# A change to a kernel

A Trainium2 kernel in raw Bass. Each change is traced through the code before it is run; then its result is given, and at the end why.

## The reference

~~~python
import numpy as np
import jax
import jax.numpy as jnp
def _softmax(x, axis=-1):
    return jax.nn.softmax(x, axis=axis)
def _gelu(x):
    return jax.nn.gelu(x, approximate=True)
def _silu(x):
    return jax.nn.silu(x)
def _sigmoid(x):
    return jax.nn.sigmoid(x)
def _layernorm(x, axis=-1, eps=1e-05):
    m = jnp.mean(x, axis=axis, keepdims=True)
    v = jnp.var(x, axis=axis, keepdims=True)
    return (x - m) / jnp.sqrt(v + eps)
def _scatter_add(tgt, idx, src, axis=0):
    return tgt.at[idx].add(src)
def _segment_sum(src, seg, n):
    return jax.ops.segment_sum(src, seg, n)
kernel_name = 'mk_adj_resnorm_d1_adj_r2_8a946d'
def setup_inputs(seed: int=0):
    np.random.seed(seed)
    _w = jnp.asarray
    def _rec_inputs():
        import jax
        import jax.numpy as jnp
        _gk = jax.random.key(seed)
        x = -9.806e-05 + 1 * jax.random.normal(jax.random.fold_in(_gk, 1), (4096, 64), jnp.float32)
        _a = jax.random.bernoulli(jax.random.fold_in(_gk, 2), 0.00195312, (4096, 4096))
        adj = _a.astype(jnp.int32)
        return (x, adj)
    x, adj = _rec_inputs()
    def _L0_gnn_setup():
        import jax, jax.numpy as jnp
        import numpy as np
        N = 4096
        D = 64
        NEG_INF = -9000000000000000.0
        LEAKY_SLOPE = 0.01
        key = jax.random.key(seed)
        k1, k2, k3 = jax.random.split(key, 3)
        h = jax.random.normal(k1, (N, D), dtype=jnp.float32)
        adj = jax.random.randint(k2, (N, N), 0, 2, dtype=jnp.int32)
        bound = float(np.sqrt(6.0 / (2 * D + 1)))
        a = jax.random.uniform(k3, (2 * D, 1), dtype=jnp.float32, minval=-bound, maxval=bound)
        return {'h': h, 'adj': adj, 'a': a}
    _L0_gnn_all = _L0_gnn_setup()
    _L0_gnn_in = {k: v for k, v in _L0_gnn_all.items() if k in ('a',)}
    del _L0_gnn_all
    return {'x': x, 'adj': adj, 'L0_gnn_a': _L0_gnn_in['a']}
def reference(x, adj, L0_gnn_a):
    import jax
    import jax.numpy as jnp
    def _L0_gnn_ref(h, adj, a):
        import jax, jax.numpy as jnp
        import numpy as np
        N = 4096
        D = 64
        NEG_INF = -9000000000000000.0
        LEAKY_SLOPE = 0.01
        a1 = a[:D, 0]
        a2 = a[D:, 0]
        src = h @ a1
        dst = h @ a2
        e = src[:, None] + dst[None, :]
        e = jnp.where(e > 0, e, LEAKY_SLOPE * e)
        e = jnp.where(adj > 0, e, NEG_INF)
        attention = jax.nn.softmax(e, axis=1)
        h_prime = attention @ h
        return h_prime
    x = _layernorm(x + _L0_gnn_ref(x, adj, L0_gnn_a), axis=-1)
    return x
_drawn_inputs = setup_inputs
def setup_inputs(seed=0):
    import zlib
    import numpy as np
    out = dict(_drawn_inputs(seed))
    spreads = {}
    factors = {}
    for name, (base, spread) in spreads.items():
        noise = np.random.default_rng([zlib.crc32(name.encode()), seed]).standard_normal(out[name].shape)
        drawn = base * np.exp(spread * noise) if base else spread * noise
        out[name] = jnp.asarray(drawn.astype(out[name].dtype))
    for name, factor in factors.items():
        out[name] = (out[name] * factor).astype(out[name].dtype)
    return out
~~~

## The kernel

This version passes the check below. Parts that the changes do not touch are left out, as marked.

~~~python
from contextlib import ExitStack
import concourse.bass as bass
from concourse import mybir
import numpy as np
ALU = mybir.AluOpType
ACT = mybir.ActivationFunctionType
AX_X = mybir.AxisListType.X
F32 = mybir.dt.float32
F16 = mybir.dt.float16
BF16 = mybir.dt.bfloat16
FP8 = mybir.dt.float8e4
I32 = mybir.dt.int32
RMAX = bass.bass_isa.ReduceOp.max
P = 128
SLOPE = 0.01
NEG_INF = -9000000000000000.0
EPS = 1e-5
# ... lines 18 to 24 left out
def gat_layernorm(nc, x, adj, a, out):
    N, D = x.shape
    NB = N // P
    T = 4
    C = NB // T
    H = 2
    UW = N // H
    UB = UW // P
    U = T * H
# ... lines 34 to 42 stand in the diff
        def sb(name, shape, dt):
            return ctx.enter_context(nc.sbuf_tensor(name, shape, dt))
        def pb(name, shape, dt):
            return ctx.enter_context(nc.psum_tensor(name, shape, dt))
        def sem(name):
            return ctx.enter_context(nc.semaphore(name))
        CLEANS, THRS, CODES, TURNED = 4, 4, 2, 2
        ring = sb("ring", [P, U, UW], I32)
        clean = sb("clean", [P, CLEANS, UW], BF16)
        thr = sb("thr", [P, THRS, UW], BF16)
        code = sb("code", [P, CODES, UW], BF16)
        turned = sb("turned", [P, TURNED, UW], BF16)
        ident = sb("ident", [P, P], F32)
        ident16 = sb("ident16", [P, P], BF16)
        ident16h = sb("ident16h", [P, P], F16)
        ones = sb("ones", [P, P], F32)
# ... lines 59 to 79 stand in the diff
        top = sb("top", [P, 3], F32)
        bias = sb("bias", [P, 2], F32)
        spread = sb("spread", [P, 4], F32)
        e12 = sb("e12", [P, 2, NB], F32)
        u = sb("u", [P, 3, NB], F32)
        f = sb("f", [P, 2, NB], F32)
        above = sb("above", [P, T, 2 * W], F32)
        both = sb("both", [P, T, 2 * W], F32)
        total = sb("total", [P, T, W], F32)
        empty = sb("empty", [P, T], F32)
        den = sb("den", [P, T], F32)
        rden = sb("rden", [P, T], F32)
        fill = sb("fill", [P, T, D], F32)
        full = sb("full", [P, T, D], F32)
        att = sb("att", [P, T, D], F32)
        z = sb("z", [P, T, D], F32)
        zsum = sb("zsum", [P, T], F32)
        mean = sb("mean", [P, T], F32)
        zc = sb("zc", [P, T, D], F32)
        sq = sb("sq", [P, T, D], F32)
        vsum = sb("vsum", [P, T], F32)
        vmean = sb("vmean", [P, T], F32)
# ... lines 102 to 107 stand in the diff
        gxt = gt[0:D, 0:BANK]
        gen_rep = gt[0:D, BANK:BANK + P]
        gx = att[:, 0, :]
        gy = sq
        pt = pb("pt", [P, 2, 2 * UW // 2], BF16)
# ... lines 113 to 136 stand in the diff
        stats_ready = sem("stats_ready")
        top_ready = sem("top_ready")
        bias_ready = sem("bias_ready")
# ... lines 140 to 147 stand in the diff
        u_ready = sem("u_ready")
        f_ready = sem("f_ready")
        ff_ready = sem("ff_ready")
        tree_step = sem("tree_step")
        tree_ready = sem("tree_ready")
        mean_summed = sem("mean_summed")
        mean_ready = sem("mean_ready")
        unit_loaded = [sem(f"unit_loaded{m}") for m in range(U)]
# ... lines 156 to 162 left out
        sums_taken = sem("sums_taken")
# ... lines 164 to 166 left out
        rows_step = sem("rows_step")
        z_ready = sem("z_ready")
        zsum_ready = sem("zsum_ready")
        sq_ready = sem("sq_ready")
        vsum_ready = sem("vsum_ready")
# ... lines 172 to 178 stand in the diff
        gen_d = sem("gen_d")
        gen_loaded = sem("gen_loaded")
# ... lines 181 to 194 left out
        def unit(c, m):
            return (c, m) if m < U else (c + 1, m - U)
# ... lines 197 to 202 stand in the diff
        @block.sync
# ... lines 204 to 212 stand in the diff
            with sp.Fori(1, C) as c:
                for m in range(U):
# ... lines 215 to 226 stand in the diff
                    sp.dma_start(out.rearrange("(k p) d -> k p d", p=P)[k], gy[:, 3, :]).then_inc(gen_stored, 16)
                    sp.wait_ge(gen_stored, (k + 1) * 16)
                load_tile(0)
                with sp.Fori(0, NB - 1) as k:
# ... lines 231 to 234 left out
        def _(pe):
            def products_wait(c, m):
                pe.wait_ge(turned_ready, at(c, m))
                if m % H == 0:
                    pe.wait_ge(sums_taken, c * T + (m // H + 1))
            def transposes(c, m, then=None):
                c, m = unit(c, m)
                pe.wait_ge(code_ready, at(c, m))
                if at(c, m, 2) is not None:
                    pe.wait_ge(turned_ready, at(c, m, 2))
                for b in range(UB):
                    if then and b == UB - 1:
                        products_wait(*unit(*then))
                    last = nc.tensor.transpose(pt[:, m % 2, b * P:(b + 1) * P],
                                               code[:, m % CODES, b * P:(b + 1) * P], ident16[:, :])
                last.then_inc(transposed, 1)
            def products(c, m):
                t = m // H
                for b in range(UB):
                    blk = (m % H) * UB + b
                    planes = turned[:, m % TURNED, b * P:(b + 1) * P].bitcast(FP8).rearrange("p (i h) -> p h i", h=2)
                    nc.tensor.matmul(acc[:, t, 0:2 * W], planes[:, 1, :],
                                     g[:, 0, blk, :, :].rearrange("p h w -> p (h w)"),
                                     start=(blk == 0), stop=(blk == NB - 1), skip_group_check=True)
                    last = nc.tensor.matmul(acc[:, t, 2 * W:4 * W], planes[:, 0, :],
# ... lines 260 to 290 stand in the diff
            for m in range(U):
                products(C - 1, m)
                if m + 2 < U:
                    transposes(C - 1, m + 2, (C - 1, m + 1))
                elif m + 1 < U:
                    products_wait(C - 1, m + 1)
            with general(pe):
                pe.wait_ge(gen_ready, 1)
                for k in range(N // BANK):
# ... lines 300 to 306 stand in the diff
                    nc.tensor.matmul(early_bank(T + 2), gen_rep[:, :], gxt[:, :], start=True, stop=True)\
                        .then_inc(gen_xt, 1)
                pe.wait_ge(gen_d, 2 * (N // BANK))
                with pe.Fori(0, NB) as k:
                    pe.wait_ge(gen_weights, k + 1)
                    for h in range(4):
                        if h >= 1:
# ... lines 314 to 324 stand in the diff
        def _(act):
            with nc.allow_non_contiguous_dma(reason="256 bytes of a"):
                act.dma_start(a_cols[0:D, :], a_col).then_inc(a_loaded, 16)
            with nc.allow_non_contiguous_dma(reason="256 bytes of a"):
                act.dma_start(a_cols[D:P, :], a_col).then_inc(a_loaded, 16)
            act.dma_start(a_rows[:, :, :], a_row.to_broadcast([P, 2, D])).then_inc(a_loaded, 16)
            def clean_adj(c, m):
# ... lines 332 to 335 left out
                nc.scalar.activation(clean[:, m % CLEANS, :], ring[:, m, :], ACT.Relu).then_inc(clean_ready, 1)
            def turn(c, m):
                act.wait_ge(transposed, at(c, m))
                if at(c, m, TURNED) is not None:
# ... lines 340 to 376 stand in the diff
            with general(act):
                with act.Fori(0, NB) as k:
                    act.wait_ge(gen_masked, k + 1)
                    nc.scalar.activation(ge, ge, ACT.Exp, bias=gv[:, 2:3], scale=1.0,
                                         accum_out=gv[:, 3:4]).then_inc(gen_weights, 1)
                    act.wait_ge(gen_var, k + 1)
# ... lines 383 to 389 stand in the diff
                                   ALU.mult))
            rows = slice(c * T, (c + 1) * T) if isinstance(c, int) else bass.ds(c * T, T)
            ops.tensor_tensor(z[:, :, :], att[:, :, :], xs[:, rows, 0:D], ALU.add).then_inc(z_ready, 1)
        def centre(eng, ops, c, link):
            eng.wait_ge(zsum_ready, c + 1)
            link(ops.tensor_tensor(mean[:, :], zsum[:, :], inv_d[:, :], ALU.mult))
            link(ops.tensor_tensor(zc[:, :, :], z[:, :, :], mean[:, :].unsqueeze(2).to_broadcast([P, T, D]),
                                   ALU.subtract))
            ops.tensor_tensor(sq[:, :, :], zc[:, :, :], zc[:, :, :], ALU.mult).then_inc(sq_ready, 1)
        ROWS_STEPS = 8
        @block.vector
        def _(dve):
            def threshold(c, m):
                c, m = unit(c, m)
                if at(c, m, THRS) is not None:
                    dve.wait_ge(code_ready, at(c, m, THRS))
                nc.vector.tensor_scalar(thr[:, m % THRS, :], d_all[:, (m % H) * UW:(m % H + 1) * UW],
                                        ns[:, tile(c, m // H)], BELOW, ALU.is_gt, ALU.max).then_inc(thr_ready, 1)
            def combine(c, m):
                dve.wait_ge(thr_ready, at(c, m))
                dve.wait_ge(clean_ready, at(c, m))
                if at(c, m, CODES) is not None:
                    dve.wait_ge(transposed, at(c, m, CODES))
                nc.vector.tensor_tensor(code[:, m % CODES, :], clean[:, m % CLEANS, :], thr[:, m % THRS, :],
                                        ALU.min).then_inc(code_ready, 1)
            def take_sums(c, t):
                dve.wait_ge(products_done, at(c, t * H + H - 1))
                if t == 0 and not (isinstance(c, int) and c == 0):
                    dve.wait_ge(total_ready, c)
                nc.vector.tensor_scalar(above[:, t, :], acc[:, t, 0:2 * W], ff[:, 0, tile(c, t)], None,
                                        ALU.mult).then_inc(above_ready, 1)
                dve.wait_ge(above_ready, c * T + (t + 1))
                nc.vector.scalar_tensor_tensor(out=both[:, t, :], in0=acc[:, t, 2 * W:4 * W],
                                               scalar=ff[:, 1, tile(c, t)], in1=above[:, t, :],
                                               op0=ALU.mult, op1=ALU.add).then_inc(sums_taken, 1)
            def recip_den(c):
                dve.wait_ge(total_ready, c + 1)
                nc.vector.tensor_scalar(empty[:, :], total[:, :, D], 0.0, None, ALU.is_equal).then_inc(den_step, 1)
                dve.wait_ge(den_step, c * 2 + 1)
                nc.vector.scalar_tensor_tensor(out=den[:, :], in0=empty[:, :], scalar=float(N), in1=total[:, :, D],
                                               op0=ALU.mult, op1=ALU.add).then_inc(den_step, 1)
                dve.wait_ge(den_step, c * 2 + 2)
                nc.vector.reciprocal(rden[:, :], den[:, :]).then_inc(rden_ready, 1)
            def sum_z(c):
                dve.wait_ge(z_ready, c + 1)
                nc.vector.tensor_reduce(zsum[:, :], z[:, :, :], AX_X, ALU.add).then_inc(zsum_ready, 1)
            def sum_sq(c):
# ... lines 437 to 465 stand in the diff
            nc.vector.tensor_scalar(u[:, 2, :], u[:, 0, :], 0.0, None, ALU.max).then_inc(u_ready, 1)
# ... lines 467 to 494 stand in the diff
                dve.wait_ge(flag_step, 2)
                nc.vector.scalar_tensor_tensor(out=spread[:, 2:3], in0=top[:, 2:3], scalar=MAX_X,
                                               in1=spread[:, 1:2], op0=ALU.is_le,
                                               op1=ALU.mult).then_inc(flag_step, 1)
                dve.wait_ge(flag_step, 3)
                nc.vector.tensor_tensor(spread[:, 3:4], spread[:, 0:1], spread[:, 2:3],
                                        ALU.mult).then_inc(flag_step, 1)
                dve.wait_ge(flag_step, 4)
                nc.vector.tensor_scalar(flag[:, :], spread[:, 3:4], -1.0, 1.0, ALU.mult,
                                        ALU.add).then_inc(flag_ready, 1)
            def chunk(c, first=False, last=False):
                for m in range(U):
                    if not (last and m + 1 == U) and not (first and m == 0):
                        threshold(c, m + 1)
                    if not (first and m < 2):
                        combine(c, m)
                    if m in (0, 2) and not first:
                        take_sums(c - 1, T - 2 + m // 2)
                    if not first:
                        if m == 3:
                            recip_den(c - 1)
                        if m == 5:
                            sum_z(c - 1)
                        if m == 6:
                            sum_sq(c - 1)
                    elif m == 3:
# ... lines 521 to 562 stand in the diff
                for k in range(N // BANK):
                    dve.wait_ge(gen_xt, 2 * k + 1)
                    nc.vector.tensor_copy(gxt, early_bank(T)[0:D, :]).then_inc(gen_d, 1)
                    dve.wait_ge(gen_xt, 2 * k + 2)
                    nc.vector.tensor_copy(d_all[:, k * BANK:(k + 1) * BANK], early_bank(T + 2)).then_inc(gen_d, 1)
                dve.wait_ge(gen_d, 2 * (N // BANK))
                STEPS = 16
                with dve.Fori(0, NB) as k:
                    chain = [0]
                    def glink(ins):
                        chain[0] += 1
                        ins.then_inc(gen_step, 1)
                        dve.wait_ge(gen_step, k * STEPS + chain[0])
                    dve.wait_ge(gen_loaded, (k + 1) * 32)
# ... lines 577 to 601 left out
                    nc.vector.tensor_scalar(gv[:, 7:8], gv[:, 5:6], 1.0 / D, EPS, ALU.mult,
                                            ALU.add).then_inc(gen_var, 1)
                    dve.wait_ge(gen_dev, k + 1)
                    glink(nc.vector.reciprocal(gv[:, 9:10], gv[:, 8:9]))
                    nc.vector.tensor_scalar(gy[:, 3, :], gy[:, 2, :], gv[:, 9:10], None, ALU.mult).then_inc(gen_res, 1)
                    assert chain[0] == STEPS
        @block.gpsimd
# ... lines 609 to 615 stand in the diff
            nc.gpsimd.memset(neg_half[:, :], -0.5).then_inc(consts_ready, 1)
            pool.wait_ge(zeroed, 3)
# ... lines 618 to 636 stand in the diff
                pool.wait_ge(tree_step, steps)
                ins = nc.gpsimd.tensor_tensor(tree[:, 0:half, :], tree[:, 0:half, :], tree[:, half:2 * half, :],
# ... lines 639 to 649 stand in the diff
                link(nc.gpsimd.tensor_tensor(vmean[:, :], vsum[:, :], inv_d[:, :], ALU.mult))
                link(nc.gpsimd.tensor_tensor(var[:, :], vmean[:, :], eps[:, :], ALU.add))
                nc.gpsimd.tensor_tensor(rstd[:, :], var[:, :], neg_half[:, :], ALU.pow).then_inc(rstd_ready, 1)
                pool.wait_ge(rstd_ready, c + 1)
            with pool.Fori(0, C - 1) as c:
                chain = [0]
                def link(ins):
                    chain[0] += 1
                    ins.then_inc(rows_step, 1)
                    pool.wait_ge(rows_step, c * ROWS_STEPS + chain[0])
                pool.wait_ge(sums_taken, c * T + 2 * T)
                nc.gpsimd.tensor_tensor(total[:, :, :], both[:, :, 0:W], both[:, :, W:2 * W],
                                        ALU.add).then_inc(total_ready, 1)
                rows_out(pool, nc.gpsimd, c, link)
                centre(pool, nc.gpsimd, c, link)
# ... lines 665 to 683 stand in the diff
    from concourse import mybir as _mybir
    from concourse.bass_utils import run_bass_kernel_spmd as _run
    nc = _bacc.Bacc("TRN2", target_bir_lowering=False, num_devices=1)
    arrays, args = {}, []
    for name, value in (("x", x), ("adj", adj), ("a", L0_gnn_a)):
# ... lines 689 to 696 left out
~~~

## The check

Each version is built for the chip and then run in the instruction-level simulator with its race detector on. The run must end, and the outputs must be finite and agree with the reference within bounds. A version can fail by a data race, a semaphore race, a deadlock, NaN or inf, wrong values, a read of memory that it has not written, or a refusal by the build. The simulator fills memory that was never written with NaN and refuses most reads of bytes that still belong to an earlier tile.

## Change 1, to the kernel above

~~~diff
--- before.py
+++ after.py
@@ -34,9 +34,11 @@
     W = D + 1
     BANK = 512
     Q = 4
-    x_b = x.rearrange("(b p) d -> p b d", p=P)
-    out_b = out.rearrange("(b p) d -> p b d", p=P)
-    adj_b = adj.rearrange("(b p) j -> b p j", p=P)
+    HALF = NB // 2
+    G = NB // 2
+    x_b = x.rearrange("(g p q) d -> p g q d", p=P, q=2)
+    out_b = out.rearrange("(g p q) d -> p g q d", p=P, q=2)
+    adj_b = adj.rearrange("(g p q) j -> g q p j", p=P, q=2)
     a_row = a.rearrange("(a n) o -> o a n", a=2)
     a_col = a.rearrange("(a n) o -> n (a o)", a=2)
     with ExitStack() as ctx:
@@ -59,21 +61,20 @@
         eps = sb("eps", [P, T], F32)
         inv_d = sb("inv_d", [P, T], F32)
         neg_half = sb("neg_half", [P, T], F32)
-        xs = sb("xs", [P, NB, W], F32)
+        xs = sb("xs", [P, NB, D], F32)
         d_all = sb("d_all", [P, N], F32)
         g = sb("g", [P, 2, NB, 2, W], F16)
         ns = sb("ns", [P, NB], F32)
         ff = sb("ff", [P, 2, NB], F32)
-        mean_row = sb("mean_row", [P, W], F32)
+        mean_row = sb("mean_row", [P, D], F32)
         flag = sb("flag", [P, 1], I32)
         x16 = sb("x16", [P, NB, 2, D], F16)
         xt16 = sb("xt16", [P, N], F16)
         g32 = sb("g32", [P, 2, NB, W], F32)
-        prod = g32[:, :, :, 0:D]
-        tree = sb("tree", [P, NB // 2, W], F32)
+        tree = sb("tree", [P, NB // 2, D], F32)
         a_rows = sb("a_rows", [P, 2, D], F32)
         a_cols = sb("a_cols", [P, 2], F32)
-        a16 = sb("a16", [P, 2], F16)
+        a16 = sb("a16", [P, 2, 2], F16)
         a_rep = sb("a_rep", [P, 2, P], F16)
         sd = sb("sd", [P, 2, NB], F32)
         stats = sb("stats", [P, 3], F32)
@@ -102,6 +103,17 @@
         var = sb("var", [P, T], F32)
         rstd = sb("rstd", [P, T], F32)
         res = sb("res", [P, T, D], F32)
+        last_total = sb("last_total", [P, T, W], F32)
+        last_empty = sb("last_empty", [P, T], F32)
+        last_den = sb("last_den", [P, T], F32)
+        last_rden = sb("last_rden", [P, T], F32)
+        last_full = sb("last_full", [P, T, D], F32)
+        last_z = sb("last_z", [P, T, D], F32)
+        last_stats = sb("last_stats", [P, T, 6], F32)
+        last_mean_var = sb("last_mean_var", [P, T, 2], F32)
+        last_var = sb("last_var", [P, T], F32)
+        last_rstd = sb("last_rstd", [P, T], F32)
+        last_res = sb("last_res", [P, T, D], F32)
         gadj, ge, gt = (ring[:, k * H:(k + 1) * H, :].rearrange("p h w -> p (h w)") for k in range(3))
         ge, gt = ge.bitcast(F32), gt.bitcast(F32)
         gv = sb("gv", [P, 10], F32)
@@ -113,24 +125,22 @@
         acc = pb("acc", [P, T, BANK], F32)
         def words(ap):
             return ap.bitcast(F32)
+        def rows_of(ap, b):
+            return ap[:, (b // 2) * 2 * P:(b // 2 + 1) * 2 * P].rearrange("p (i q) -> p q i", q=2)[:, b % 2, :]
         def early_bank(k):
             return acc[:, k, :] if k < T else pt[:, (k - T) // 2, :].bitcast(F32)[:, (k % 2) * BANK:(k % 2 + 1) * BANK]
         x_loaded = [sem(f"x_loaded{q}") for q in range(Q)]
         a_loaded = sem("a_loaded")
         zeroed = sem("zeroed")
         x_high = sem("x_high")
-        x_low = sem("x_low")
+        x_low = [sem(f"x_low{q}") for q in range(Q)]
         a16_step = sem("a16_step")
         a_rep_ready = sem("a_rep_ready")
         x_transposed = sem("x_transposed")
         xt_copied = sem("xt_copied")
-        dot_d = sem("dot_d")
-        dot_s = sem("dot_s")
-        d_ready = sem("d_ready")
-        s_ready = sem("s_ready")
+        sd_summed = sem("sd_summed")
+        sd_ready = sem("sd_ready")
         ns_ready = sem("ns_ready")
-        absmax_ready = sem("absmax_ready")
-        absmax_top = sem("absmax_top")
         consts_ready = sem("consts_ready")
         d_summed = sem("d_summed")
         d_copied = sem("d_copied")
@@ -140,8 +150,8 @@
         e_ready = sem("e_ready")
         e_scaled = sem("e_scaled")
         g32_ready = sem("g32_ready")
-        ghi_ready = sem("ghi_ready")
-        g_ready = sem("g_ready")
+        ghi_ready = [sem(f"ghi_ready{half}") for half in range(2)]
+        glo_ready = [sem(f"glo_ready{half}") for half in range(2)]
         flag_step = sem("flag_step")
         flag_ready = sem("flag_ready")
         u_step = sem("u_step")
@@ -172,7 +182,10 @@
         rstd_ready = sem("rstd_ready")
         res_ready = sem("res_ready")
         res_stored = sem("res_stored")
-        last_var = sem("last_var")
+        last_step = sem("last_step")
+        last_var_ready = sem("last_var_ready")
+        last_rstd_ready = sem("last_rstd_ready")
+        last_res_ready = sem("last_res_ready")
         last_stored = sem("last_stored")
         gen_ready = sem("gen_ready")
         gen_xt = sem("gen_xt")
@@ -197,6 +210,10 @@
         def at(c, m, back=0):
             n = c * U + (m + 1 - back)
             return None if isinstance(n, int) and n < 1 else n
+        def pairs(ap):
+            return ap.rearrange("p (g q) d -> p g q d", q=2)
+        def tile_rows(c, t):
+            return adj_b[c * (T // 2) + t // 2, t % 2]
         def tile(c, t):
             n = c * T + t
             return slice(n, n + 1) if isinstance(n, int) else bass.ds(n, 1)
@@ -204,9 +221,10 @@
         def _(sp):
             bq = NB // Q
             for q in range(Q):
-                sp.dma_start(xs[:, q * bq:(q + 1) * bq, 0:D], x_b[:, q * bq:(q + 1) * bq, :]).then_inc(x_loaded[q], 16)
+                sp.dma_start(pairs(xs)[:, q * bq // 2:(q + 1) * bq // 2], x_b[:, q * bq // 2:(q + 1) * bq // 2])\
+                    .then_inc(x_loaded[q], 16)
             def load(c, m):
-                sp.dma_start(ring[:, m, :], adj_b[c * T + m // H, :, (m % H) * UW:(m % H + 1) * UW])\
+                sp.dma_start(ring[:, m, :], tile_rows(c, m // H)[:, (m % H) * UW:(m % H + 1) * UW])\
                     .then_inc(unit_loaded[m], 16)
             for m in range(U):
                 load(0, m)
@@ -215,12 +233,13 @@
                     sp.wait_ge(clean_ready, c * U + (m + 1 - U))
                     load(c, m)
             for t in range(T):
-                sp.wait_ge(res_ready, t + 1)
-                sp.dma_start(out_b[:, (C - 1) * T + t, :], res[:, t, :]).then_inc(last_stored, 16)
+                sp.wait_ge(last_res_ready, t + 1)
+                sp.dma_start(out_b[:, (C - 1) * (T // 2) + t // 2, t % 2, :], last_res[:, t, :])\
+                    .then_inc(last_stored, 16)
             sp.wait_ge(last_stored, T * 16)
             with general(sp):
                 def load_tile(k):
-                    sp.dma_start(gadj, adj_b[k]).then_inc(gen_loaded, 16)
+                    sp.dma_start(gadj, adj.rearrange("(k p) j -> k p j", p=P)[k]).then_inc(gen_loaded, 16)
                     sp.dma_start(gx, x.rearrange("(k p) d -> k p d", p=P)[k]).then_inc(gen_loaded, 16)
                 def store_tile(k):
                     sp.wait_ge(gen_res, k + 1)
@@ -260,31 +279,45 @@
                                             g[:, 1, blk, :, :].rearrange("p h w -> p (h w)"),
                                             start=False, stop=(blk == NB - 1), skip_group_check=True)
                 last.then_inc(products_done, 1)
-            pe.wait_ge(consts_ready, 8)
+            pe.wait_ge(consts_ready, 7)
             for q in range(Q):
                 pe.wait_ge(x_high, q + 1)
-                pe.wait_ge(x_low, q + 1)
+                pe.wait_ge(x_low[q], 1)
                 for b in range(NB // Q):
-                    last = nc.tensor.transpose(early_bank(q).bitcast(F16)[:, b * P:(b + 1) * P],
+                    last = nc.tensor.transpose(rows_of(early_bank(q).bitcast(F16), b),
                                                x16[:, q * (NB // Q) + b, :, :].rearrange("p h d -> p (h d)"),
                                                ident16h[:, :])
                 last.then_inc(x_transposed, 1)
             pe.wait_ge(a_rep_ready, 2)
+            for q in range(Q):
+                pe.wait_ge(xt_copied, q + 1)
+                for b in range(q * NB // Q, (q + 1) * NB // Q):
+                    last = nc.tensor.matmul(early_bank(7)[:, 4 * b:4 * b + 4], rows_of(xt16, b),
+                                            a16[:, :, :].rearrange("p h a -> p (h a)"), start=True, stop=True)
+            last.then_inc(sd_summed, 1)
             for k in range(N // BANK):
-                pe.wait_ge(xt_copied, max(k // 2 + 1, k - 3))
+                if k >= 3:
+                    pe.wait_ge(d_copied, k - 2)
                 for h in range(2):
-                    last = nc.tensor.matmul(early_bank((k + T) % 8), a_rep[:, h, :], xt16[:, k * BANK:(k + 1) * BANK],
+                    last = nc.tensor.matmul(early_bank(T + k % 3), a_rep[:, h, :], xt16[:, k * BANK:(k + 1) * BANK],
                                             start=(h == 0), stop=(h == 1))
                 last.then_inc(d_summed, 1)
+            pe.wait_ge(tree_ready, 1)
+            nc.tensor.matmul(early_bank(T - 1)[:, 0:D], ones[:, :], tree[:, 0, :], start=True, stop=True)\
+                .then_inc(mean_summed, 1)
             pe.wait_ge(d_copied, N // BANK)
+            pe.wait_ge(sd_ready, 1)
+            pe.wait_ge(mean_ready, 1)
             transposes(0, 0)
+            pe.wait_ge(glo_ready[0], 2)
             transposes(0, 1, (0, 0))
-            pe.wait_ge(tree_ready, 1)
-            nc.tensor.matmul(early_bank(T - 1)[:, 0:W], ones[:, :], tree[:, 0, :], start=True, stop=True)\
-                .then_inc(mean_summed, 1)
-            pe.wait_ge(mean_ready, 1)
-            pe.wait_ge(g_ready, 2)
-            with pe.Fori(0, C - 1) as c:
+            products(0, 0)
+            transposes(0, 2, (0, 1))
+            pe.wait_ge(glo_ready[1], 2)
+            for m in range(1, U):
+                products(0, m)
+                transposes(0, m + 2, (0, m + 1))
+            with pe.Fori(1, C - 1) as c:
                 for m in range(U):
                     products(c, m)
                     transposes(c, m + 2, (c, m + 1))
@@ -300,7 +333,7 @@
                     if k >= 1:
                         pe.wait_ge(gen_d, 2 * k)
                     for b in range(4):
-                        last = nc.tensor.transpose(early_bank(T)[0:D, b * P:(b + 1) * P], xs[:, 4 * k + b, 0:D],
+                        last = nc.tensor.transpose(rows_of(early_bank(T)[0:D, :], b), xs[:, 4 * k + b, :],
                                                    ident[:, :])
                     last.then_inc(gen_xt, 1)
                     pe.wait_ge(gen_d, 2 * k + 1)
@@ -314,11 +347,11 @@
                             pe.wait_ge(gen_copied, k * 4 + h)
                         for b in range(8):
                             last = nc.tensor.transpose(early_bank(T + b // 4)[:, (b % 4) * P:(b % 4 + 1) * P],
-                                                       ge[:, (h * 8 + b) * P:(h * 8 + b + 1) * P], ident[:, :])
+                                                       rows_of(ge, h * 8 + b), ident[:, :])
                         last.then_inc(gen_turned, 1)
                     pe.wait_ge(gen_copied, k * 4 + 4)
                     for b in range(NB):
-                        last = nc.tensor.matmul(acc[:, 0, 0:D], gt[:, b * P:(b + 1) * P], xs[:, b, 0:D],
+                        last = nc.tensor.matmul(acc[:, 0, 0:D], gt[:, b * P:(b + 1) * P], xs[:, b, :],
                                                 start=(b == 0), stop=(b == NB - 1))
                     last.then_inc(gen_summed, 1)
         @block.scalar
@@ -340,37 +373,39 @@
                     act.wait_ge(products_done, at(c, m, TURNED))
                 nc.scalar.copy(words(turned[:, m % TURNED, :]), words(pt[:, m % 2, :])).then_inc(turned_ready, 1)
             for q in range(Q):
-                act.wait_ge(x_loaded[q], 16)
-                bs = slice(q * (NB // Q), (q + 1) * (NB // Q))
-                nc.scalar.copy(x16[:, bs, 0, :], xs[:, bs, 0:D]).then_inc(x_high, 1)
-            for q in range(Q):
                 act.wait_ge(x_transposed, q + 1)
                 nc.scalar.copy(words(xt16[:, q * (N // Q):(q + 1) * (N // Q)]), early_bank(q)).then_inc(xt_copied, 1)
-            for k in range(N // BANK):
+            def copy_d(k):
                 act.wait_ge(d_summed, k + 1)
-                nc.scalar.copy(d_all[:, k * BANK:(k + 1) * BANK], early_bank((k + T) % 8)).then_inc(d_copied, 1)
+                nc.scalar.copy(d_all[:, k * BANK:(k + 1) * BANK], early_bank(T + k % 3)).then_inc(d_copied, 1)
+            for k in range(3):
+                copy_d(k)
             act.wait_ge(bias_ready, 2)
             nc.scalar.activation(e12[:, 0, :], sd[:, 1, :], ACT.Exp, bias=bias[:, 0:1], scale=1.0)\
                 .then_inc(e_ready, 1)
             nc.scalar.activation(e12[:, 1, :], sd[:, 1, :], ACT.Exp, bias=bias[:, 1:2], scale=SLOPE)\
                 .then_inc(e_ready, 1)
+            for k in range(3, N // BANK):
+                copy_d(k)
             act.wait_ge(u_ready, 2)
             nc.scalar.activation(f[:, 0, :], u[:, 1, :], ACT.Exp, scale=1.0 - SLOPE).then_inc(f_ready, 1)
             nc.scalar.activation(f[:, 1, :], u[:, 2, :], ACT.Exp, scale=SLOPE - 1.0).then_inc(f_ready, 1)
             act.wait_ge(f_ready, 2)
             nc.scalar.mul(ff[:, 0, :], f[:, 0, :], 1.0 / ABOVE_BYTE).then_inc(ff_ready, 1)
             nc.scalar.mul(ff[:, 1, :], f[:, 1, :], 1.0 / BELOW_BYTE).then_inc(ff_ready, 1)
+            act.wait_ge(mean_summed, 1)
+            nc.scalar.copy(mean_row[:, :], early_bank(T - 1)[:, 0:D]).then_inc(mean_ready, 1)
             clean_adj(0, 0)
+            for w in range(2):
+                act.wait_ge(g32_ready, 2 + w + 1)
+                nc.scalar.copy(g[:, w, HALF:NB, 0, :], g32[:, w, HALF:NB, :]).then_inc(ghi_ready[1], 1)
             clean_adj(0, 1)
-            def chunk(c, first=False, last=False):
+            def chunk(c, last=False):
                 for m in range(U):
                     turn(c, m)
-                    if first and m == 0:
-                        act.wait_ge(mean_summed, 1)
-                        nc.scalar.copy(mean_row[:, :], early_bank(T - 1)[:, 0:W]).then_inc(mean_ready, 1)
                     if not (last and m + 2 >= U):
                         clean_adj(c, m + 2)
-            chunk(0, first=True)
+            chunk(0)
             with act.Fori(1, C - 1) as c:
                 chunk(c)
             chunk(C - 1, last=True)
@@ -383,7 +418,7 @@
                     nc.scalar.activation(gv[:, 8:9], gv[:, 7:8], ACT.Sqrt).then_inc(gen_dev, 1)
         def rows_out(eng, ops, c, link):
             eng.wait_ge(rden_ready, c + 1)
-            link(ops.tensor_tensor(fill[:, :, :], mean_row[:, 0:D].unsqueeze(1).to_broadcast([P, T, D]),
+            link(ops.tensor_tensor(fill[:, :, :], mean_row[:, :].unsqueeze(1).to_broadcast([P, T, D]),
                                    empty[:, :].unsqueeze(2).to_broadcast([P, T, D]), ALU.mult))
             link(ops.tensor_tensor(full[:, :, :], total[:, :, 0:D], fill[:, :, :], ALU.add))
             link(ops.tensor_tensor(att[:, :, :], full[:, :, :], rden[:, :].unsqueeze(2).to_broadcast([P, T, D]),
@@ -437,29 +472,33 @@
                 dve.wait_ge(sq_ready, c + 1)
                 nc.vector.tensor_reduce(vsum[:, :], sq[:, :, :], AX_X, ALU.add).then_inc(vsum_ready, 1)
             dve.wait_ge(a_loaded, 48)
-            nc.vector.tensor_copy(a16[:, 0:1], a_cols[:, 1:2]).then_inc(a16_step, 1)
+            nc.vector.tensor_copy(a16[:, 0, :], a_cols[:, :]).then_inc(a16_step, 1)
             dve.wait_ge(a16_step, 1)
-            nc.vector.tensor_tensor(a16[:, 1:2], a_cols[:, 1:2], a16[:, 0:1], ALU.subtract).then_inc(a16_step, 1)
+            nc.vector.tensor_tensor(a16[:, 1, :], a_cols[:, :], a16[:, 0, :], ALU.subtract).then_inc(a16_step, 1)
             dve.wait_ge(a16_step, 2)
             for h in range(2):
-                nc.vector.tensor_copy(a_rep[:, h, :], a16[:, h:h + 1].to_broadcast([P, P])).then_inc(a_rep_ready, 1)
+                nc.vector.tensor_copy(a_rep[:, h, :], a16[:, h, 1:2].to_broadcast([P, P])).then_inc(a_rep_ready, 1)
+            dve.sem_inc(sums_taken, T)
             for q in range(Q):
                 dve.wait_ge(x_loaded[q], 16)
                 bs = slice(q * (NB // Q), (q + 1) * (NB // Q))
-                nc.vector.tensor_tensor(prod[:, 1, bs, :], xs[:, bs, 0:D],
-                                        a_rows[:, 1:2, :].to_broadcast([P, NB // Q, D]), ALU.mult).then_inc(dot_d, 1)
-                dve.wait_ge(dot_d, q + 1)
-                nc.vector.tensor_reduce(sd[:, 1, bs], prod[:, 1, bs, :], AX_X, ALU.add).then_inc(d_ready, 1)
-            dve.wait_ge(d_ready, Q)
+                nc.vector.tensor_copy(x16[:, bs, 0, :], xs[:, bs, :]).then_inc(x_high, 1)
+                if q % 2 == 1:
+                    dve.wait_ge(x_high, q + 1)
+                    nc.vector.tensor_tensor(x16[:, bs, 1, :], xs[:, bs, :], x16[:, bs, 0, :],
+                                            ALU.subtract).then_inc(x_low[q], 1)
+            nc.vector.tensor_reduce(stats[:, 2:3], xs[:, :, :], mybir.AxisListType.XY, ALU.max,
+                                    apply_absolute_value=True)
+            dve.wait_ge(sd_summed, 1)
+            nc.vector.tensor_reduce(sd[:, :, :], early_bank(7)[:, 0:4 * NB].rearrange("p (b h a) -> p a b h", h=2, a=2),
+                                    AX_X, ALU.add).then_inc(sd_ready, 1)
+            dve.wait_ge(sd_ready, 1)
             nc.vector.tensor_reduce(stats[:, 0:1], sd[:, 1, :], AX_X, ALU.max)
             nc.vector.tensor_reduce(stats[:, 1:2], sd[:, 1, :], AX_X, ALU.min, negate=True).then_inc(stats_ready, 1)
-            dve.wait_ge(dot_s, 1)
-            nc.vector.tensor_reduce(sd[:, 0, :], prod[:, 0, :, :], AX_X, ALU.add).then_inc(s_ready, 1)
+            nc.vector.tensor_scalar(ns[:, :], sd[:, 0, :], -1.0, None, ALU.mult).then_inc(ns_ready, 1)
             dve.wait_ge(top_ready, 1)
             nc.vector.tensor_scalar(bias[:, 0:1], top[:, 0:1], -1.0, None, ALU.mult).then_inc(bias_ready, 1)
             nc.vector.tensor_scalar(bias[:, 1:2], top[:, 0:1], -SLOPE, None, ALU.mult).then_inc(bias_ready, 1)
-            dve.wait_ge(s_ready, 1)
-            nc.vector.tensor_scalar(ns[:, :], sd[:, 0, :], -1.0, None, ALU.mult).then_inc(ns_ready, 1)
             nc.vector.tensor_scalar(u[:, 0, :], sd[:, 0, :], top[:, 0:1], None, ALU.add).then_inc(u_step, 1)
             dve.wait_ge(u_step, 1)
             nc.vector.tensor_scalar(u[:, 1, :], u[:, 0, :], 0.0, None, ALU.min).then_inc(u_ready, 1)
@@ -467,28 +506,34 @@
             dve.wait_ge(e_ready, 2)
             nc.vector.tensor_scalar(e12[:, :, :], e12[:, :, :], G_SCALE, None, ALU.mult).then_inc(e_scaled, 1)
             dve.wait_ge(e_scaled, 1)
+            nc.vector.tensor_copy(g32[:, :, :, D], e12[:, :, :]).then_inc(e_scaled, 1)
+            def scale_x(w, half):
+                bs = slice(half * HALF, (half + 1) * HALF)
+                nc.vector.tensor_tensor(g32[:, w, bs, 0:D], xs[:, bs, :],
+                                        e12[:, w, bs].unsqueeze(2).to_broadcast([P, HALF, D]),
+                                        ALU.mult).then_inc(g32_ready, 1)
+            def low_part(half):
+                bs = slice(half * HALF, (half + 1) * HALF)
+                dve.wait_ge(ghi_ready[half], 2)
+                nc.vector.tensor_tensor(g[:, 1, bs, 1, :], g32[:, 1, bs, :], g[:, 1, bs, 0, :],
+                                        ALU.subtract).then_inc(glo_ready[half], 1)
             for w in range(2):
-                nc.vector.tensor_tensor(g32[:, w, :, :], xs[:, :, :],
-                                        e12[:, w, :].unsqueeze(2).to_broadcast([P, NB, W]),
-                                        ALU.mult).then_inc(g32_ready, 1)
+                scale_x(w, 0)
+                dve.wait_ge(e_scaled, 2)
                 dve.wait_ge(g32_ready, w + 1)
-                nc.vector.tensor_copy(g[:, w, :, 0, :], g32[:, w, :, :]).then_inc(ghi_ready, 1)
-                if w == 0:
-                    dve.wait_ge(d_copied, N // BANK)
-                    dve.wait_ge(ns_ready, 1)
-                    threshold(0, 0)
-                    threshold(0, 1)
-                    combine(0, 0)
-            dve.wait_ge(ghi_ready, 2)
-            nc.vector.tensor_tensor(g[:, 1, :, 1, :], g32[:, 1, :, :], g[:, 1, :, 0, :],
-                                    ALU.subtract).then_inc(g_ready, 1)
+                nc.vector.tensor_copy(g[:, w, 0:HALF, 0, :], g32[:, w, 0:HALF, :]).then_inc(ghi_ready[0], 1)
+            dve.wait_ge(d_copied, N // BANK)
+            dve.wait_ge(ns_ready, 1)
+            threshold(0, 0)
+            combine(0, 0)
+            low_part(0)
+            for w in range(2):
+                scale_x(w, 1)
+            threshold(0, 1)
             combine(0, 1)
-            nc.vector.tensor_reduce(stats[:, 2:3], xs[:, :, 0:D], mybir.AxisListType.XY, ALU.max,
-                                    apply_absolute_value=True).then_inc(absmax_ready, 1)
-            dve.sem_inc(sums_taken, T)
+            low_part(1)
             dve.wait_ge(ff_ready, 2)
             def raise_flag():
-                dve.wait_ge(absmax_top, 1)
                 nc.vector.tensor_scalar(spread[:, 0:1], top[:, 0:1], top[:, 1:2], MAX_SPREAD, ALU.add,
                                         ALU.is_le).then_inc(flag_step, 1)
                 nc.vector.tensor_scalar(spread[:, 1:2], top[:, 2:3], MIN_X, None, ALU.is_ge).then_inc(flag_step, 1)
@@ -521,42 +566,48 @@
                         raise_flag()
                     if m in (4, 6):
                         take_sums(c, m // 2 - 2)
-            done = [(C - 1) * ROWS_STEPS]
+                    if last and m == 6:
+                        last_rows(0)
+                        last_scale(0)
+            done = [0]
             def link(ins):
                 done[0] += 1
-                ins.then_inc(rows_step, 1)
-                dve.wait_ge(rows_step, done[0])
+                ins.then_inc(last_step, 1)
+                dve.wait_ge(last_step, done[0])
             def last_rows(t):
+                one = slice(t, t + 1)
                 dve.wait_ge(sums_taken, T + (C - 1) * T + t + 1)
-                link(nc.vector.tensor_tensor(total[:, t, :], both[:, t, 0:W], both[:, t, W:2 * W], ALU.add))
-                link(nc.vector.tensor_scalar(empty[:, t:t + 1], total[:, t, D:W], 0.0, None, ALU.is_equal))
-                link(nc.vector.scalar_tensor_tensor(out=den[:, t:t + 1], in0=empty[:, t:t + 1], scalar=float(N),
-                                                    in1=total[:, t, D:W], op0=ALU.mult, op1=ALU.add))
-                nc.vector.reciprocal(rden[:, t:t + 1], den[:, t:t + 1])
-                link(nc.vector.scalar_tensor_tensor(out=full[:, t, :], in0=mean_row[:, 0:D],
-                                                    scalar=empty[:, t:t + 1], in1=total[:, t, 0:D],
+                link(nc.vector.tensor_tensor(last_total[:, t, :], both[:, t, 0:W], both[:, t, W:2 * W], ALU.add))
+                link(nc.vector.tensor_scalar(last_empty[:, one], last_total[:, t, D:W], 0.0, None, ALU.is_equal))
+                link(nc.vector.scalar_tensor_tensor(out=last_den[:, one], in0=last_empty[:, one], scalar=float(N),
+                                                    in1=last_total[:, t, D:W], op0=ALU.mult, op1=ALU.add))
+                nc.vector.reciprocal(last_rden[:, one], last_den[:, one])
+                link(nc.vector.scalar_tensor_tensor(out=last_full[:, t, :], in0=mean_row[:, :],
+                                                    scalar=last_empty[:, one], in1=last_total[:, t, 0:D],
                                                     op0=ALU.mult, op1=ALU.add))
-                link(nc.vector.scalar_tensor_tensor(out=z[:, t, :], in0=full[:, t, :], scalar=rden[:, t:t + 1],
-                                                    in1=xs[:, (C - 1) * T + t, 0:D], op0=ALU.mult, op1=ALU.add))
-                link(nc.vector.tensor_reduce(zsum[:, t:t + 1], z[:, t, :], AX_X, ALU.add))
-                link(nc.vector.scalar_tensor_tensor(out=zc[:, t, :], in0=zsum[:, t:t + 1].to_broadcast([P, D]),
-                                                    scalar=-1.0 / D, in1=z[:, t, :], op0=ALU.mult, op1=ALU.add))
-                link(nc.vector.tensor_tensor(sq[:, t, :], zc[:, t, :], zc[:, t, :], ALU.mult))
-                nc.vector.tensor_reduce(vsum[:, t:t + 1], sq[:, t, :], AX_X, ALU.add).then_inc(vsum_ready, 1)
+                link(nc.vector.scalar_tensor_tensor(out=last_z[:, t, :], in0=last_full[:, t, :],
+                                                    scalar=last_rden[:, one], in1=xs[:, (C - 1) * T + t, :],
+                                                    op0=ALU.mult, op1=ALU.add))
+                link(nc.vector.bn_stats(last_stats[:, t, :], last_z[:, t, :]))
+                link(nc.vector.bn_aggr(last_mean_var[:, t, :], last_stats[:, t, :]))
+                nc.vector.tensor_scalar(last_var[:, one], last_mean_var[:, t, 1:2], EPS, None,
+                                        ALU.add).then_inc(last_var_ready, 1)
             def last_scale(t):
-                dve.wait_ge(rstd_ready, C + t)
-                nc.vector.tensor_scalar(res[:, t, :], zc[:, t, :], rstd[:, t:t + 1], None,
-                                        ALU.mult).then_inc(res_ready, 1)
+                dve.wait_ge(last_rstd_ready, t + 1)
+                nc.vector.tensor_scalar(last_res[:, t, :], last_z[:, t, :], last_mean_var[:, t, 0:1],
+                                        last_rstd[:, t:t + 1], ALU.subtract, ALU.mult).then_inc(last_res_ready, 1)
             chunk(0, first=True)
             with dve.Fori(1, C - 1) as c:
                 chunk(c)
             chunk(C - 1, last=True)
-            dve.wait_ge(res_stored, (C - 1) * 16)
-            for t in range(T):
-                if t >= 2:
-                    take_sums(C - 1, t)
-                last_rows(t)
-                last_scale(t)
+            last_rows(1)
+            last_scale(1)
+            take_sums(C - 1, 2)
+            last_rows(2)
+            last_scale(2)
+            take_sums(C - 1, 3)
+            last_rows(3)
+            last_scale(3)
             with general(dve):
                 dve.wait_ge(clean_ready, C * U)
                 nc.vector.tensor_copy(gen_rep, a_cols[0:D, 1:2].to_broadcast([D, P])).then_inc(gen_ready, 1)
@@ -609,7 +660,6 @@
         def _(pool):
             for square in (ident16h, ident16, ident):
                 nc.gpsimd.memset(square[:, :], 0.0).then_inc(zeroed, 1)
-            nc.gpsimd.memset(xs[:, :, D:W], 1.0).then_inc(consts_ready, 1)
             nc.gpsimd.memset(ones[:, :], 1.0).then_inc(consts_ready, 1)
             nc.gpsimd.memset(eps[:, :], EPS).then_inc(consts_ready, 1)
             nc.gpsimd.memset(inv_d[:, :], 1.0 / D).then_inc(consts_ready, 1)
@@ -618,19 +668,16 @@
             for square in (ident16h, ident16, ident):
                 nc.gpsimd.affine_select(out=square[:, :], in_=square[:, :], compare_op=ALU.not_equal, fill=1.0,
                                         base=0, pattern=[[-1, P]], channel_multiplier=1).then_inc(consts_ready, 1)
-            for q in range(Q):
+            for q in (0, 2):
                 pool.wait_ge(x_high, q + 1)
                 bs = slice(q * (NB // Q), (q + 1) * (NB // Q))
-                nc.gpsimd.tensor_tensor(x16[:, bs, 1, :], xs[:, bs, 0:D], x16[:, bs, 0, :],
-                                        ALU.subtract).then_inc(x_low, 1)
-            pool.wait_ge(stats_ready, 1)
-            nc.gpsimd.partition_all_reduce(top[:, 0:2], stats[:, 0:2], P, RMAX).then_inc(top_ready, 1)
-            pool.wait_ge(a_loaded, 48)
-            nc.gpsimd.tensor_tensor(prod[:, 0, :, :], xs[:, :, 0:D], a_rows[:, 0:1, :].to_broadcast([P, NB, D]),
-                                    ALU.mult).then_inc(dot_s, 1)
-            pool.wait_ge(consts_ready, 8)
+                nc.gpsimd.tensor_tensor(x16[:, bs, 1, :], xs[:, bs, :], x16[:, bs, 0, :],
+                                        ALU.subtract).then_inc(x_low[q], 1)
+            pool.wait_ge(x_high, Q)
             half = NB // 2
             nc.gpsimd.tensor_tensor(tree[:, :, :], xs[:, 0:half, :], xs[:, half:NB, :], ALU.add).then_inc(tree_step, 1)
+            pool.wait_ge(stats_ready, 1)
+            nc.gpsimd.partition_all_reduce(top[:, :], stats[:, :], P, RMAX).then_inc(top_ready, 1)
             steps = 1
             while half > 1:
                 half //= 2
@@ -639,11 +686,11 @@
                                               ALU.add)
                 ins.then_inc(tree_step if half > 1 else tree_ready, 1)
                 steps += 1
-            pool.wait_ge(ghi_ready, 1)
-            nc.gpsimd.tensor_tensor(g[:, 0, :, 1, :], g32[:, 0, :, :], g[:, 0, :, 0, :],
-                                    ALU.subtract).then_inc(g_ready, 1)
-            pool.wait_ge(absmax_ready, 1)
-            nc.gpsimd.partition_all_reduce(top[:, 2:3], stats[:, 2:3], P, RMAX).then_inc(absmax_top, 1)
+            for half in range(2):
+                pool.wait_ge(ghi_ready[half], 1)
+                bs = slice(half * HALF, (half + 1) * HALF)
+                nc.gpsimd.tensor_tensor(g[:, 0, bs, 1, :], g32[:, 0, bs, :], g[:, 0, bs, 0, :],
+                                        ALU.subtract).then_inc(glo_ready[half], 1)
             pool.wait_ge(mean_ready, 1)
             def deviation(c, link):
                 pool.wait_ge(vsum_ready, c + 1)
@@ -665,19 +712,13 @@
                 deviation(c, link)
                 link(nc.gpsimd.tensor_tensor(res[:, :, :], zc[:, :, :],
                                              rstd[:, :].unsqueeze(2).to_broadcast([P, T, D]), ALU.mult))
-                pool.dma_start(out_b[:, bass.ds(c * T, T), :], res[:, :, :]).then_inc(res_stored, 16)
+                pool.dma_start(out_b[:, bass.ds(c * (T // 2), T // 2)], pairs(res)).then_inc(res_stored, 16)
                 pool.wait_ge(res_stored, (c + 1) * 16)
                 assert chain[0] == ROWS_STEPS
             for t in range(T):
-                pool.wait_ge(vsum_ready, C + t)
-                nc.gpsimd.tensor_tensor(vmean[:, t:t + 1], vsum[:, t:t + 1], inv_d[:, t:t + 1],
-                                        ALU.mult).then_inc(last_var, 1)
-                pool.wait_ge(last_var, 2 * t + 1)
-                nc.gpsimd.tensor_tensor(var[:, t:t + 1], vmean[:, t:t + 1], eps[:, t:t + 1],
-                                        ALU.add).then_inc(last_var, 1)
-                pool.wait_ge(last_var, 2 * t + 2)
-                nc.gpsimd.tensor_tensor(rstd[:, t:t + 1], var[:, t:t + 1], neg_half[:, t:t + 1],
-                                        ALU.pow).then_inc(rstd_ready, 1)
+                pool.wait_ge(last_var_ready, t + 1)
+                nc.gpsimd.tensor_tensor(last_rstd[:, t:t + 1], last_var[:, t:t + 1], neg_half[:, t:t + 1],
+                                        ALU.pow).then_inc(last_rstd_ready, 1)
 def kernel(x, adj, L0_gnn_a):
     import numpy as _np
     import concourse.bacc as _bacc
~~~

### Trace

1. The diff in order.
- Views: `x_b`, `out_b` and `adj_b` become `(g p q)` with q=2. HALF=16.
- Buffers: `xs`, `tree` and `mean_row` lose the ones column. `a16` becomes [P,2,2], `prod` goes, and eleven `last_*` buffers arrive.
- PSUM: `rows_of` is a step-2 view of 256 columns.
- The dot and absmax semaphores go.
- SP: paired loads and `last_res` stores.
- PE: the consts wait drops from 8 to 7. x transposes go through `rows_of`, sd matmuls go to bank 7, d uses banks 4-6, the mean matmul is earlier, and chunk 0 is peeled.
- ACT: x16 copies leave; `copy_d` and `mean_row` are reordered, and the copies of the upper g halves arrive.
- DVE: x16, sd, `scale_x`, `low_part` and the last rows through `bn_stats`.
- Pool: two low parts, an early tree, one all-reduce and only a pow at the end.

2. Space, in bytes per partition.
- Ring 65536, clean 16384, thr 16384, code 8192 and turned 8192 make 114688.
- Identities and ones 1536 and three constants 48 make 116272.
- xs 8192, d_all 16384, g 16640, ns and ff 384, mean and flag 260, x16 8192, xt16 8192, g32 16640 and tree 4096 make 195252.
- a_rows, a_cols, a16 and a_rep add 1040. sd, stats, top, bias and spread add 304. e12, u and f add 896, giving 197492.
- above, both and total add 5200. Seven [T,D] tiles add 7168. Nine [T] tiles add 144, giving 210004.
- The `last_*` set adds 4320 and `gv` 40, giving 214364.

The SBUF page of the Trainium skill gives 224 KiB active (229376) and about 208 KiB (212992) after the descriptor scratch. The total lies 1372 above the second figure and well below the first. That figure is approximate, and what this builder reserves is not printed. A refusal is therefore possible, not established.

3. Constants: does `consts_ready` still reach 7? ones, eps, inv_d and neg_half give four, and the three `affine_select` give three. Pool drops its own wait, but `pool.wait_ge(mean_ready, 1)` follows ACT, which follows PE past `consts_ready` 7. Closed.

4. x16: DVE raises `x_high` 1 to 4. DVE writes the low part for q=1 and 3, Pool for q=0 and 2, each on its own `x_low[q]`. PE waits on both. Closed.

5. x transposes write `rows_of(early_bank(q).bitcast(F16), b)`, two-byte elements at step 2. The PSUM page of the Trainium skill says a two-byte transpose writes pairs into one word, so a stepped output lands elsewhere than its pattern gives. By that page block 0 fills words 0, 2, 4 and so on, and the odd words stay unwritten. On silicon `xt16` is wrong. Whether the simulator follows the pairing is not shown, so this is a likely fault without a fixed symptom.

6. sd: for b=0..31 columns 4b..4b+3 of bank 7 are written with `start=True`. That clears bits, not data, and nothing accumulates there, so earlier columns survive. The 128 columns read as `(b h a)` reduce over h to sd[a][b]. `a16[:, h, 1:2]` supplies the same dst weight to `a_rep`. Closed.

7. Banks: d uses 4, 5, 6, 4 and so on. k=3 waits `d_copied` 1, k=7 waits 5. The mean matmul takes bank 3 after `xt_copied` 4. Transposes into pt wait `d_copied` 8 and `sd_ready`; products wait behind `mean_ready`. No overlap is open.

8. Could chunk 0 deadlock? ACT does `clean_adj(0, 0)`, then waits `g32_ready` 3. DVE reaches that after `combine(0, 0)`, `low_part(0)` and `scale_x(0, 1)`, with `ghi_ready[0]` supplied by DVE itself. ACT then does `clean_adj(0, 1)`, and `combine(0, 1)` follows. `dve.sem_inc(sums_taken, T)` is earlier than PE's first product wait. PE's `glo_ready[0]` 2 comes from Pool and `low_part(0)`. No cycle.

9. g32: column D is written under `e_scaled` 2, and DVE waits for it before its copies. ACT's `g32_ready` 3 comes later on DVE, behind that wait. Closed.

10. Is stats column 2 ready for the all-reduce? It precedes the `stats_ready` increment on DVE, with a wait on `sd_ready` between. `raise_flag` then reads `top[:, 2:3]` after `top_ready`. Closed.

11. Last rows: at m=6 `sum_sq(c - 1)` precedes `last_rows(0)`, so Pool can finish its loop and reach `last_var_ready`. The `last_*` tiles are not shared with Pool's `total` or `z`. `last_rden` is read two linked steps later. Closed.

12. Node order in the products. `xs[p, 2g+q]` now holds node 256g + 2p + q, and `g32` and g inherit it: g block 0, partition 1 is node 2; block 1, partition 0 is node 1. The adjacency columns stay natural: `tile_rows(c, m // H)[:, (m % H) * UW:(m % H + 1) * UW]`, then clean and code with no permutation. Does the code transpose reorder them? It is untouched: `code[:, m % CODES, b * P:(b + 1) * P]`. Its block 0, partition 1 is node 1. `products` pairs it with `g[:, 0, blk, :, :]`, block 0, partition 1, which is node 2.

Middle trip, blk=17: mask partition 5 is node 2181; g gives 8*256 + 10 + 1 = 2059. Last, blk=31, partition 127: both 4095. Block 0, partition 0 also agrees; nearly all others do not. The fallback does use `rows_of(ge, h * 8 + b)`, which shows the order that xs requires. No printed line applies it to the code transpose on the main path.

13. Effect: each row averages about eight wrong neighbours with wrong weights. Everything stays finite, the output rows themselves are right, and the error is of the size of the attention term itself, so layer normalisation does not hide it.

14. Weighing: step 12 is certain on every schedule and gives finite wrong values. Step 2 (a refusal near the limit) and step 5 (stepped two-byte transposes) would be met earlier, but each rests on builder or simulator behaviour that no printed line fixes. No race or deadlock was found. The forecast is wrong values from masks and g in different node orders.

Verdict before the run: it gives wrong values (chance of passing: 4 in 100).

### Result

The version was refused by the build.

~~~text
AssertionError: ran out of SBUF while allocating tensor last_z (dt.float32[128, 4, 64]); need 1024B, have 288B (base=229056, top=229344)
  line 735, in kernel: gat_layernorm(nc, *args, out)
  line 111, in gat_layernorm: last_z = sb("last_z", [P, T, D], F32)
  line 46, in sb: return ctx.enter_context(nc.sbuf_tensor(name, shape, dt))
~~~

## Trying a fix

Step 2 named this refusal as possible. `last_z` needs 1024 bytes from base 229056, and 288 remain below 229344. From `last_z` on, the later buffers and `gv` ask for 2304 bytes when padded to 32, so 2016 are missing. The new `last_*` lines caused it. `total`, `full` and `z` are free in time: Pool's last reads of them precede `z_ready` and `sq_ready`, which `sum_z` and `sum_sq` wait for before `last_rows(0)`. Sharing them frees 3104 bytes. The change also left two faults behind the refusal. Step 12: the code transpose keeps natural blocks against paired `g`, so it needs `rows_of`. Step 5: the stepped F16 transpose output; contiguous blocks in PSUM with the interleave moved into the ACT copy keep `xt16` natural.

~~~diff
--- before.py
+++ after.py
@@ -104,10 +104,10 @@
         rstd = sb("rstd", [P, T], F32)
         res = sb("res", [P, T, D], F32)
-        last_total = sb("last_total", [P, T, W], F32)
+        last_total = total
         last_empty = sb("last_empty", [P, T], F32)
         last_den = sb("last_den", [P, T], F32)
         last_rden = sb("last_rden", [P, T], F32)
-        last_full = sb("last_full", [P, T, D], F32)
-        last_z = sb("last_z", [P, T, D], F32)
+        last_full = full
+        last_z = z
         last_stats = sb("last_stats", [P, T, 6], F32)
         last_mean_var = sb("last_mean_var", [P, T, 2], F32)
@@ -266,5 +266,5 @@
                         products_wait(*unit(*then))
                     last = nc.tensor.transpose(pt[:, m % 2, b * P:(b + 1) * P],
-                                               code[:, m % CODES, b * P:(b + 1) * P], ident16[:, :])
+                                               rows_of(code[:, m % CODES, :], b), ident16[:, :])
                 last.then_inc(transposed, 1)
             def products(c, m):
@@ -285,5 +285,5 @@
                 pe.wait_ge(x_low[q], 1)
                 for b in range(NB // Q):
-                    last = nc.tensor.transpose(rows_of(early_bank(q).bitcast(F16), b),
+                    last = nc.tensor.transpose(early_bank(q).bitcast(F16)[:, b * P:(b + 1) * P],
                                                x16[:, q * (NB // Q) + b, :, :].rearrange("p h d -> p (h d)"),
                                                ident16h[:, :])
@@ -375,5 +375,7 @@
             for q in range(Q):
                 act.wait_ge(x_transposed, q + 1)
-                nc.scalar.copy(words(xt16[:, q * (N // Q):(q + 1) * (N // Q)]), early_bank(q)).then_inc(xt_copied, 1)
+                nc.scalar.copy(
+                    xt16[:, q * (N // Q):(q + 1) * (N // Q)].rearrange("p (g i j) -> p g j i", i=P, j=2),
+                    early_bank(q).bitcast(F16).rearrange("p (g j i) -> p g j i", i=P, j=2)).then_inc(xt_copied, 1)
             def copy_d(k):
                 act.wait_ge(d_summed, k + 1)
~~~

The shared buffers leave about 1088 bytes below the limit, and their earlier readers are ordered before `last_rows(0)`. Masks and `g` then contract in one node order, and no F16 transpose has a stepped output. The semaphore counts are unchanged. New risks are the three-free-dimension ACT copy and the reuse of `z` under the race detector. The unpatched lines after the allocations, `bn_stats` and the paired DMAs included, have not been built yet. A pass is more likely than not. Chance of passing: 66 in 100.

The patched version passed the check.

The run confirms that the patched version builds and stays within the check's bounds; it was not run on a chip. The patch cures the refusal without adding a wait. It gives up separate buffers for `last_total`, `last_full` and `last_z`, and the word-wise `xt16` copy. No run took the `rows_of` hunk or the `xt16` pair alone, so no run proves either needed; the case for the first is the node order in the printed code, and for the second the pairing that step 5 cites. The 2304, 2016, 3104 and 1088 bytes rest on an inferred rounding to 32.

## Why change 1 failed

The Trainium skill's SBUF page gives the limit: 224 KiB a partition less 16 KiB of descriptor scratch, about 208 KiB. In this kernel `sb` enters each tensor into `ctx`, so every one counts for the whole kernel, however short its use. Before the change the tensors needed 210236, which kept them below it. The eleven `last_*` buffers add 4320 and `a16` adds 4, while dropping the ones column returns only 196. The message fits: the tensors before `last_z` sum to 212116, and `base=229056` lies 16940 above that, which is the 16384 bytes of scratch plus 556 more.

On a chip. The build refuses this version, so no program exists and nothing reaches a chip.

The trace in hindsight. Step 2 went wrong at its end. Its sum of 214364 is right and lies over 212992, yet it ends "A refusal is therefore possible, not established" because "what this builder reserves is not printed". Taking the SBUF page's figure as the limit gives a refusal from the step's own sum, and padding only adds to it. Step 14 saw that a refusal "would be met earlier", but still forecast wrong values.

Steps 12 and 13 name a second fault, and the printed lines support it: masks stay in natural node order while `g` follows the paired order. No run showed its symptom, since the failing version was never built. The patched version lacks it.

Step 5's stepped two-byte transposes are gone from the patched version as well. What the simulator does with that form remains unshown.

To carry over. When a change adds SBUF tensors to a nearly full kernel, add up every allocation that is held at the same time (in this kernel all of them, since `sb` enters each into `ctx`) and compare it with 224 KiB less the 16 KiB descriptor scratch per partition. A sum above that is a forecast of refusal, which comes before any fault of values. A sum just below it can still be refused, because rounding of each tensor adds to it.
